# A change to a kernel

A Trainium2 kernel in Tile for eight cores. Each change is traced through the code before it is run; then its result is given, and at the end why.

## The inputs

From the reference program:

~~~python
kernel_name = 'mk_adaln_ffn_d2_seqx_r8_3965dc'
~~~

The reference program's inputs, by name, type and shape, before any split over the cores:

~~~text
x: bfloat16 [8, 128, 128]
cond_8: bfloat16 [8, 8]
L0_cond_W_base: bfloat16 [128, 128]
L0_cond_b_base: bfloat16 [128]
L0_cond_As: bfloat16 [8, 16, 128]
L0_cond_Bs: bfloat16 [8, 128, 16]
L0_ffn_router_w: bfloat16 [8, 128]
L0_ffn_w1: bfloat16 [8, 512, 128]
L0_ffn_b1: bfloat16 [8, 512]
L0_ffn_w2: bfloat16 [8, 128, 512]
L0_ffn_b2: bfloat16 [8, 128]
L1_cond_W_up: bfloat16 [8, 256, 128]
L1_cond_b_up: bfloat16 [8, 256]
L1_cond_W_gate: bfloat16 [8, 256, 128]
L1_cond_b_gate: bfloat16 [8, 256]
L1_cond_W_down: bfloat16 [8, 128, 256]
L1_cond_b_down: bfloat16 [8, 128]
L1_ffn_Wg: bfloat16 [128, 8]
L1_ffn_W1: bfloat16 [8, 128, 512]
L1_ffn_b1: bfloat16 [8, 512]
L1_ffn_W2: bfloat16 [8, 512, 128]
L1_ffn_b2: bfloat16 [8, 128]
~~~

## The kernel

This version passes the check below.

~~~python
import concourse.bass as bass
from concourse import mybir
from concourse.masks import make_identity
A = mybir.ActivationFunctionType
O = mybir.AluOpType
E = mybir.EngineType
BF = mybir.dt.bfloat16
F32 = mybir.dt.float32
ALL8 = ("core_a", "core_b", "hbm")
GROUPS = [list(range(8))]
class Late:
    def __init__(self, make, root=None, idx=None):
        self.make, self.root, self.idx, self.tile = make, root, idx, None
    def __getitem__(self, idx):
        if Late.emitting:
            return self.get()[idx]
        return Late(None, self, idx)
    def get(self):
        if self.root is not None:
            return self.root.get()[self.idx]
        if self.tile is None:
            self.tile = self.make()
        return self.tile
Late.emitting = False
def real(x):
    return x.get() if isinstance(x, Late) else x
ORDER = [
    0, 1, 2, 23, 25, 3, 4, 24, 5, 69, 26, 6, 65, 7, 27, 66, 28, 8, 9, 29, 10, 15, 11, 31, 30, 32, 70, 71, 13,
    33, 72, 16, 73, 75, 76, 74, 17, 34, 77, 14, 18, 78, 19, 35, 36, 37, 38, 39, 40, 67, 20, 102, 79, 103, 104,
    80, 81, 82, 83, 41, 84, 85, 105, 42, 93, 94, 86, 95, 106, 43, 44, 96, 97, 87, 98, 107, 99, 100, 45, 110,
    111, 88, 108, 112, 46, 113, 68, 101, 114, 90, 115, 109, 116, 89, 117, 127, 128, 129, 21, 12, 130, 47, 22,
    118, 119, 120, 131, 121, 122, 132, 48, 133, 134, 92, 135, 123, 136, 49, 137, 138, 124, 139, 141, 50, 142,
    143, 125, 149, 140, 144, 150, 126, 151, 145, 51, 152, 146, 162, 91, 52, 163, 164, 165, 147, 170, 179, 53,
    180, 181, 166, 153, 182, 171, 148, 172, 54, 221, 167, 222, 187, 183, 168, 173, 184, 223, 188, 224, 169,
    185, 189, 55, 174, 155, 190, 227, 193, 186, 194, 60, 195, 201, 228, 191, 196, 202, 203, 61, 225, 204, 207,
    197, 208, 209, 226, 210, 63, 156, 198, 157, 158, 205, 159, 160, 199, 211, 57, 256, 257, 258, 259, 200,
    212, 215, 216, 56, 217, 229, 59, 161, 213, 154, 218, 264, 214, 265, 58, 266, 267, 230, 219, 231, 176, 62,
    232, 175, 241, 177, 242, 233, 243, 64, 244, 178, 192, 235, 245, 236, 237, 206, 220, 234, 246, 238, 239,
    247, 250, 240, 249, 251, 268, 248, 252, 253, 254, 255, 269, 274, 272, 270, 260, 271, 273, 290, 275, 276,
    278, 277, 261, 280, 262, 263, 279, 283, 284, 282, 289, 281, 285, 286, 291, 287, 288, 292, 293, 294, 295,
    296, 299, 300, 297, 310, 311, 305, 301, 312, 313, 298, 315, 303, 302, 325, 326, 327, 314, 328, 304, 316,
    317, 318, 306, 307, 308, 320, 319, 321, 330, 309, 322, 355, 323, 356, 331, 357, 358, 359, 324, 360, 361,
    362, 338, 339, 334, 363, 364, 365, 329, 366, 367, 335, 368, 332, 369, 370, 371, 399, 333, 372, 373, 374,
    375, 376, 377, 378, 400, 403, 336, 337, 407, 404, 379, 380, 340, 341, 408, 342, 343, 401, 344, 345, 346,
    347, 348, 402, 349, 350, 351, 352, 381, 353, 411, 405, 406, 354, 419, 412, 415, 409, 420, 382, 383, 384,
    385, 386, 387, 388, 416, 389, 390, 391, 413, 392, 393, 394, 395, 414, 410, 396, 397, 422, 421, 423, 424,
    425, 398, 426, 427, 417, 428, 418, 429, 430, 431,
]
class Plan:
    def __init__(self):
        self.ops = []
    def op(self, eng, dur, fn, **how):
        self.ops.append(fn)
    def emit(self):
        assert sorted(ORDER) == list(range(len(self.ops)))
        for i in ORDER:
            self.ops[i]()
RELU = "AAAVAVAM"
PRE = ""
RANKS = ((0, "V", 5), (1, "V", 0), (2, "V", 5), (3, "A", 2), (4, "V", 0), (5, "A", 5), (7, "A", 0), (6, "V", 2))
HIDB = "VV"
NOUT = 2
ON_DVE = (4, 6, 7)
def input_shard_spec():
    return {"x": (ALL8, None, None), "cond_8": (ALL8, None)}
def kernel(tc, ins, outs):
    nc = tc.nc
    out = outs[0]
    ins = {k: v[tuple(slice(None) for _ in v.shape)] for k, v in ins.items()}
    with tc.sbuf_pool(name="sb", bufs=1) as P, tc.psum_pool(name="ps", bufs=1) as Q:
        def fch(t, q):
            return t[:, 256 * (q // 2) + q % 2:256 * (q // 2) + 256:2]
        def sb(name, shape, dt=BF):
            return P.tile(shape, dt, name=name)
        def ps(name, shape, bank, dt=F32):
            return Late(lambda: Q.tile(shape, dt, name=name, offset=2048 * bank))
        x_tc = sb("x_tc", [128, 128])
        wbase = sb("wbase", [128, 128])
        as_n = sb("as_n", [128, 128])
        bs_n = sb("bs_n", [128, 8, 16])
        w_er = sb("w_er", [128, 1])
        condr = sb("condr", [1, 8])
        padA = sb("padA", [128, 896])
        rw_n, b1r, b2r, bbase = padA[:, 0:128], padA[:, 128:640], padA[:, 640:768], padA[:, 768:896]
        padB = sb("padB", [128, 1152])
        B2b = sb("B2b", [128, 2, 4, 128])
        B1r, bd_r = padB[:, 0:512], padB[:, 512:640]
        bu_r, bg_r = padB[:, 640:896], padB[:, 896:1152]
        w1n = [sb(f"w1n{e}", [128, 4, 128]) for e in range(4)]
        w2n = [sb(f"w2n{e}", [128, 512]) for e in range(4)]
        wo1 = sb("wo1", [128, 2, 128])
        wo2 = sb("wo2", [128, 512])
        sd1 = sb("sd1", [128, 256])
        sd2 = sb("sd2", [128, 256])
        RW1 = sb("RW1", [128, 8, 256])
        RW2 = sb("RW2", [128, 8, 256])
        wu_n = sb("wu_n", [128, 2, 128])
        wg_n = sb("wg_n", [128, 2, 128])
        wd_n = sb("wd_n", [128, 256])
        wgs = sb("wgs", [128, 8])
        W1 = [sb(f"W1_{q}", [128, 2, 512]) for q in range(4)]
        W2 = [sb(f"W2_{q}", [128, 2, 4, 128]) for q in range(4)]
        idf = sb("idf", [128, 128], F32)
        idb = sb("idb", [128, 128])
        sel = sb("sel", [128, 8, 128])
        ones = sb("ones", [128, 128])
        LT = sb("LT", [128, 128])
        LA = sb("LA", [64, 8, 64])
        negm = sb("negm", [128, 1], F32)
        wdg = sb("wdg", [128, 2, 128], F32)
        wgd = sb("wgd", [128, 128])
        gbp = sb("gbp", [128, 128])
        warm = sb("warm", [128, 128])
        bsT = sb("bsT", [128, 128])
        weh = sb("weh", [128, 128])
        wel = sb("wel", [128, 128])
        xT = sb("xT", [128, 128])
        xch = sb("xch", [128, 128])
        xcl = sb("xcl", [128, 128])
        rwT = sb("rwT", [128, 8])
        b1c = sb("b1c", [128, 4, 8], F32)
        wT = [sb(f"wT{e}", [128, 8, 128]) for e in range(4)]
        yv = [sb(f"yv{i}", [128, 128]) for i in range(8)]
        dg = [sb(f"dg{i}", [128, 128]) for i in range(8)]
        ye = [sb(f"ye{i}", [128, 4, 128]) for i in range(2)]
        ids = sb("ids", [128, 8])
        dm = [sb(f"dm{i}", [128, 128]) for i in range(8)]
        g = sb("g", [128, 8], F32)
        gT = sb("gT", [128, 128])
        x1h = sb("x1h", [128, 128])
        x1l = sb("x1l", [128, 128])
        wuT = sb("wuT", [128, 6, 128])
        bdc = sb("bdc", [128, 1])
        hb = [sb(f"h{i}", [128, 4, 128]) for i in range(4)]
        hg = [sb(f"hg{i}", [128, 4, 128]) for i in range(8)]
        cmax = sb("cmax", [1, 8], F32)
        cidx = sb("cidx", [1, 8], mybir.dt.uint32)
        lg = sb("lg", [128, 8], F32)
        m8 = sb("m8", [128, 8], F32)
        th = sb("th", [128, 8], F32)
        ee = sb("ee", [128, 8], F32)
        em = sb("em", [128, 8], F32)
        zz = [sb(f"zz{i}", [128, 1], F32) for i in range(4)]
        sil = [sb(f"sil{j}", [128, 128], F32) for j in range(2)]
        hid = [sb(f"hid{j}", [128, 128], F32) for j in range(2)]
        hidb = [sb(f"hidb{j}", [128, 128]) for j in range(2)]
        xc1 = sb("xc1", [128, 128])
        sc = sb("sc", [128, 8], F32)
        nsc = sb("nsc", [128, 8], F32)
        G = sb("G", [128, 8], F32)
        cnt = [sb(f"cnt{e}", [128, 1], F32) for e in range(8)]
        gm = [sb(f"gm{e}", [128, 1], F32) for e in range(8)]
        ob = sb("ob", [128, 128])
        every = [sb(f"every{i}", [128 // NOUT, 1024]) for i in range(NOUT)]
        jv = [sb(f"jv{e}", [128, 1024]) for e in range(8)]
        def dummies(n, bank):
            if n:
                d = Q.tile([128, 128], F32, name="dum", offset=2048 * bank)
                for _ in range(n):
                    nc.tensor.matmul(d[:], lhsT=warm[:], rhs=warm[:], start=True, stop=True)
        plan = Plan()
        Late.emitting = False
        op = plan.op
        N1 = 0.065
        cold = [1.0]
        def mm(out, lhsT, rhs, start, stop, r, bank, n=128, w=(), f32=False, at=0.0, boost=0.0):
            def emit():
                nc.tensor.matmul(real(out), lhsT=lhsT, rhs=rhs, start=start, stop=stop, skip_group_check=True)
            op("PE", max(0.03, N1 * cold[0] * n / 128) * (4 if f32 else 1), emit, r=r, w=w, bank=bank, at=at, boost=boost)
        def tr(out, in_, ident, r, bank, n=128, at=0.0):
            op("PE", max(0.03, N1 * cold[0] * n / 128), lambda: nc.tensor.transpose(real(out), in_, ident), r=r, bank=bank, at=at)
        def act(dur, fn, r=(), w=(), bank=(), **k):
            op("ACT", dur, fn, r=r, w=w, bank=bank, **k)
        def dve(dur, fn, r=(), w=(), bank=(), **k):
            op("DVE", dur, fn, r=r, w=w, bank=bank, **k)
        def pool(dur, fn, r=(), w=(), **k):
            op("POOL", dur, fn, r=r, w=w, **k)
        V, S, T, PL = nc.vector, nc.scalar, nc.tensor, nc.gpsimd
        with tc.manual_schedule():
            V.memset(warm[:], 0.0)
            make_identity(nc, idf[:])
            V.memset(padA[:].bitcast(F32), 0.0)
            V.memset(ones[:].bitcast(F32), 0.0)
            V.memset(ones[0:1], 1.0)
            V.tensor_copy(idb[:], idf[:])
            V.memset(wo2[64:128].bitcast(F32), 0.0)
            V.memset(gbp[:].bitcast(F32), 0.0)
            V.memset(padB[:].bitcast(F32), 0.0)
            V.memset(LT[:].bitcast(F32), 0.0)
            V.memset(negm[:], -1.0)
            V.memset(negm[0:8], 0.0)
            V.memset(wdg[:], 0.0)
            V.memset(wgd[:].bitcast(F32), 0.0)
            nc.sync.dma_start(out=bs_n[:], in_=ins["L0_cond_Bs"].rearrange("e o r -> o e r"))
            S.preload_act_table_set("silu_and_others")
            S.dma_start(out=x_tc[:], in_=ins["x"][0])
            pid = S.partition_id()
            S.dma_start(out=wo1[:], in_=ins["L0_ffn_w1"][4:8].rearrange("e (h p j) c -> (e h) p j c", h=2, j=2)[bass.ds(pid, 1)].rearrange("a p j c -> p (a j) c"))
            S.dma_start(out=wo2[0:64], in_=ins["L0_ffn_w2"][4:8].rearrange("e (h c) f -> (e h) c f", h=2)[bass.ds(pid, 1)].rearrange("a c f -> c (a f)"))
            nc.sync.dma_start(out=as_n[:], in_=ins["L0_cond_As"].rearrange("e r c -> (e r) c"))
            nc.sync.dma_start(out=wbase[:], in_=ins["L0_cond_W_base"])
            PL.dma_start(out=w_er[:], in_=ins["cond_8"][0].unsqueeze(1).to_broadcast([8, 16]))
            PL.dma_start(out=condr[:], in_=ins["cond_8"])
            PL.dma_start(out=bbase[0:1], in_=ins["L0_cond_b_base"].unsqueeze(0))
            PL.dma_start(out=rw_n[0:8], in_=ins["L0_ffn_router_w"])
            PL.dma_start(out=b1r[0:8], in_=ins["L0_ffn_b1"])
            PL.dma_start(out=b2r[0:8], in_=ins["L0_ffn_b2"])
            def loads(*es):
                for e in es:
                    nc.sync.dma_start(out=w1n[e][:].rearrange("p (h j) c -> p h j c", h=2), in_=ins["L0_ffn_w1"][e].rearrange("(h p j) c -> p h j c", h=2, j=2))
                    nc.sync.dma_start(out=w2n[e][:], in_=ins["L0_ffn_w2"][e])
            loads(0, 1, 2, 3)
            share_cc = tc.collective(replica_groups=GROUPS, shared_outs=[RW1[:], RW2[:]], sems=2)
            cc1 = share_cc.__enter__()
            dummies(17, 6)
            fill = ps("fill", [128, 128], 3)
            def filler(at):
                op("PE", 0.107, lambda: nc.tensor.matmul(fill[:], lhsT=warm[:], rhs=warm[:], start=True, stop=True), bank=[3], at=at)
            for q in range(13):
                filler((2.45, 2.56, 2.67, 2.95, 3.06, 3.17, 3.28, 3.39, 3.6, 3.7, 3.8, 3.9, 4.0)[q])
            T_OWN = 4.9
            t_w = [4.45, 5.7, 6.5, 7.3]
            pool(0.52, lambda: PL.dma_start(out=wgs[:], in_=ins["L1_ffn_Wg"]), w=["wgs_"], at=4.1)
            op("Qwgs", 2.0, lambda: None, r=["wgs_"], w=["wgs"])
            pool(0.52, lambda: PL.dma_start(out=B1r[0:8], in_=ins["L1_ffn_b1"]), w=["B1r_"], at=4.1)
            op("QB1r", 2.0, lambda: None, r=["B1r_"], w=["B1r"])
            pool(0.15, lambda: PL.tensor_tensor(ids[:], idb[:, 0:8], idb[:, 8:16], O.add), w=["ids"], at=4.1)
            for q in (32, 40):
                pool(0.15, lambda q=q: PL.tensor_tensor(ids[:], ids[:], idb[:, q:q + 8], O.add), r=["ids"], w=["ids"])
            pool(0.98, lambda: PL.tensor_copy(sel[:], ids[:].unsqueeze(2).to_broadcast([128, 8, 128])), r=["ids"], w=["sel"])
            pool(0.13, lambda: PL.tensor_copy(wgd[:, 0:8], wgs[:]), r=["wgs"], w=["wgd"])
            pool(0.13, lambda: PL.tensor_copy(wgd[:, 8:16], wgs[:]), r=["wgs"], w=["wgd"])
            cold[0] = 1.65
            pt = ps("pt", [128, 256], 6, BF)
            pt2 = ps("pt2", [128, 128], 7, BF)
            tr(pt[:, 0:128], bs_n[:].rearrange("o e r -> o (e r)"), idb[:], (), [6], at=2.75)
            dve(0.19, lambda: V.tensor_scalar(bsT[:], pt[:, 0:128], w_er[:, 0:1], 2.0, O.mult, O.mult), w=["bsT"], bank=[6], at=3.15)
            tr(pt2[:], x_tc[:], idb[:], (), [7], at=2.8)
            dve(0.13, lambda: V.tensor_copy(xT[:], pt2[:]), w=["xT"], bank=[7])
            pw = ps("pw", [128, 128], 6)
            mm(pw[:], wbase[:], idb[:], True, False, (), [6], at=3.6)
            mm(pw[:], as_n[:], bsT[:], False, True, ["bsT"], [6], at=3.2)
            act(0.16, lambda: S.activation(weh[:], pw[:], A.Copy), w=["weh"], bank=[6])
            dve(0.2, lambda: V.tensor_tensor(wel[:], pw[:], weh[:], O.subtract), r=["weh"], w=["wel"], bank=[6])
            px = ps("px", [128, 128], 7)
            mm(px[:], bbase, ones[:], True, False, (), [7], at=3.65)
            mm(px[:], weh[:], xT[:], False, True, ["weh", "xT"], [7])
            act(0.16, lambda: S.activation(xch[:], px[:], A.Copy), w=["xch"], bank=[7])
            mm(px[:], wel[:], xT[:], False, True, ["wel", "xT"], [7])
            dve(0.2, lambda: V.tensor_tensor(xcl[:], px[:], xch[:], O.subtract), r=["xch"], w=["xcl"], bank=[7])
            pr = ps("pr", [128, 40], 6, BF)
            tr(pr[:, 0:8], rw_n, idb[:, 0:8], (), [6], n=8, at=4.5)
            for j in range(4):
                tr(pr[:, 8 + 8 * j:16 + 8 * j], fch(b1r, j), idb[:, 0:8], (), [6], n=8, at=4.95)
            dve(0.1, lambda: V.tensor_copy(b1c[:], pr[:, 8:40].rearrange("p (j e) -> p j e", j=4)), w=["b1c"], bank=[6])
            dve(0.07, lambda: V.tensor_copy(rwT[:], pr[:, 0:8]), w=["rwT"], bank=[6])
            def own_half():
                tp = ps("town", [128, 512], 4, BF)
                for j in range(2):
                    tr(tp[:, 128 * j:128 * j + 128], wo1[:, j], idb[:], (), [4], at=T_OWN)
                for j in range(4):
                    tr(tp[:, 256 + 64 * j:320 + 64 * j], fch(wo2, j), idb[:, 0:64], (), [4], n=64, at=T_OWN + 0.9)
                dve(0.2, lambda: V.tensor_copy(sd1[:], tp[:, 0:256]), w=["sd1"], bank=[4])
                dve(0.2, lambda: V.tensor_copy(sd2[:], tp[:, 256:512]), w=["sd2"], bank=[4])
                def share1():
                    for sem, dst, src in zip(cc1.sems, (RW1, RW2), (sd1, sd2)):
                        cc1.remote_dma_broadcast_einops(dst[:], src[:], remote_sem=sem, repeat="R p f -> S p R f")
                    for sem, dst in zip(cc1.sems, (RW1, RW2)):
                        cc1.wait_inc(sem, 16, acquire=[dst[:]])
                    share_cc.__exit__(None, None, None)
                pool(0.2, share1, r=["sd1", "sd2"], w=["shared"])
                op("Q1", 2.1, lambda: None, r=["shared"], w=["RW1"])
                pool(0.04, lambda: PL.memset(W1[0][0:1, 0, 0:2], 0.0), r=["shared"], w=["gateW"])
                op("Q1", 1.46, lambda: None, r=["RW1"], w=["RW2"])
            def transp(e):
                if e == 0:
                    ta, tb = ps("t0a", [128, 4, 128], 0, BF), ps("t0b", [128, 4, 128], 1, BF)
                    ba, bb = 0, 1
                else:
                    t = ps(f"t{e}", [128, 8, 128], e % 2, BF)
                    ta, tb, ba, bb = t[:, 0:4], t[:, 4:8], e % 2, e % 2
                for j in range(4):
                    tr(ta[:, j], w1n[e][:, j], idb[:], (), [ba], at=t_w[e])
                if e == 0:
                    dve(0.33, lambda: V.tensor_copy(wT[e][:, 0:4], ta[:]), w=["w1T0"], bank=[ba])
                for j in range(4):
                    tr(tb[:, j], fch(w2n[e], j), idb[:], (), [bb], at=t_w[e] + 0.45)
                if e == 0:
                    dve(0.33, lambda: V.tensor_copy(wT[e][:, 4:8], tb[:]), w=["w2T0"], bank=[bb])
                else:
                    dve(0.6, lambda: V.tensor_copy(wT[e][:], t[:]), w=[f"w1T{e}", f"w2T{e}"], bank=[ba])
            def up(e):
                how = RELU[e]
                if how == "M":
                    ua, ub = ps("u7a", [128, 2, 128], 1), ps("u7b", [128, 2, 128], 2)
                    uj = [ua[:, 0], ua[:, 1], ub[:, 0], ub[:, 1]]
                    bj = [1, 1, 2, 2]
                else:
                    b = (2, 3, 2, 3, 0, 3, 0, 1)[e]
                    u = ps(f"u{e}", [128, 4, 128], b)
                    uj = [u[:, j] for j in range(4)]
                    bj = [b] * 4
                pre = str(e) in PRE
                if pre:
                    for j in range(4):
                        mm(uj[j], fch(b1r, j), sel[:, e], j == 0, False, ["sel"], [bj[j]], at=4.95)
                for j in range(4):
                    if e < 4:
                        mm(uj[j], wT[e][:, j], xch[:], not pre, True, [f"w1T{e}", "xch"], [bj[j]])
                    else:
                        mm(uj[j], RW1[:, 2 * (e - 4) + j // 2, 128 * (j % 2):128 * (j % 2) + 128], xch[:], not pre, True, ["RW1", "xch"], [bj[j]])
                h = hb[e % 4]
                if pre and how == "A":
                    act(0.48, lambda: S.activation(h[:], u[:], A.Relu), w=[f"h{e % 4}.{j}" for j in range(4)], bank=[b])
                elif pre:
                    dve(0.6, lambda: V.tensor_scalar(h[:], u[:], 0.0, None, O.max), w=[f"h{e % 4}.{j}" for j in range(4)], bank=[b])
                else:
                    for j in range(4):
                        if (how == "M" and j >= 2) or how == "V":
                            dve(0.26, lambda j=j: V.tensor_scalar(h[:, j], real(uj[j]), b1c[:, j, e:e + 1], 0.0, O.add, O.max), r=["b1c"], w=[f"h{e % 4}.{j}"], bank=[bj[j]])
                        else:
                            act(0.25, lambda j=j: S.activation(h[:, j], real(uj[j]), A.Relu, bias=b1c[:, j, e:e + 1]), r=["b1c"], w=[f"h{e % 4}.{j}"], bank=[bj[j]])
            def down(e):
                b = 4 if e % 2 == 0 else 6
                y = ps(f"y{e}", [128, 128], b)
                for j in range(4):
                    if e < 4:
                        mm(y[:], hb[e % 4][:, j], wT[e][:, 4 + j], j == 0, j == 3, [f"w2T{e}", f"h{e % 4}.{j}"], [b])
                    else:
                        mm(y[:], hb[e % 4][:, j], RW2[:, 2 * (e - 4):2 * (e - 4) + 2, 64 * j:64 * j + 64], j == 0, j == 3, ["RW2", f"h{e % 4}.{j}"], [b])
                act(0.16, lambda: S.activation(yv[e][:], y[:], A.Copy), w=[f"yv{e}"], bank=[b])
            pl = ps("pl", [128, 8], 7)
            mm(pl[:], xch[:], rwT[:], True, False, ["xch", "rwT"], [7], n=8)
            mm(pl[:], xcl[:], rwT[:], False, True, ["xcl", "rwT"], [7], n=8)
            dve(0.07, lambda: V.tensor_copy(lg[:], pl[:]), w=["lg"], bank=[7])
            dve(0.08, lambda: V.max(m8[:], lg[:]), r=["lg"], w=["m8"])
            dve(0.13, lambda: V.tensor_scalar(ee[:], lg[:], m8[:, 0:1], None, O.subtract), r=["lg", "m8"], w=["ee"])
            act(0.1, lambda: S.activation(th[:], ee[:], A.Tanh, scale=0.5), r=["ee"], w=["th"])
            dve(0.07, lambda: V.tensor_scalar(ee[:], th[:], -1.0, 1.0, O.mult, O.add), r=["th"], w=["ee"])
            dve(0.12, lambda: V.reciprocal(ee[:], ee[:]), r=["ee"], w=["ee"])
            dve(0.08, lambda: V.scalar_tensor_tensor(ee[:], th[:], 1.0, ee[:], O.add, O.mult, accum_out=zz[0][:]), r=["th", "ee"], w=["ee", "z0"])
            dve(0.14, lambda: V.scalar_tensor_tensor(em[:], lg[:], m8[:, 1:2], ee[:], O.is_ge, O.mult, accum_out=zz[1][:]), r=["lg", "ee"], w=["em", "z1"])
            dve(0.07, lambda: V.scalar_tensor_tensor(zz[2][:], zz[0][:], 1e-9, zz[1][:], O.mult, O.add), r=["z0", "z1"], w=["z2"])
            dve(0.08, lambda: V.reciprocal(zz[3][:], zz[2][:]), r=["z2"], w=["z3"])
            dve(0.13, lambda: V.tensor_scalar(g[:], em[:], zz[3][:, 0:1], None, O.mult), r=["em", "z3"], w=["g"])
            pool(0.13, lambda: PL.tensor_copy(gbp[:, 0:8], g[:]), r=["g"], w=["gbp"])
            for e in range(8):
                pool(0.34, lambda e=e: PL.tensor_scalar(dg[e][:], idb[:], g[:, e:e + 1], 1.0, O.mult, O.mult), r=["g"], w=[f"dg{e}"])
            dve(0.08, lambda: V.max(cmax[:], condr[:]), w=["cmax"], at=3.45)
            dve(0.08, lambda: V.max_index(cidx[:], cmax[:], condr[:]), r=["cmax"], w=["cidx"])
            def late_loads():
                ei = nc.sync.value_load(cidx[0:1, 0:1], min_val=0, max_val=7)
                nc.sync.dma_start(out=wu_n[:], in_=ins["L1_cond_W_up"][bass.ds(ei, 1)].rearrange("a (p j) d -> p (a j) d", j=2))
                nc.sync.dma_start(out=wg_n[:], in_=ins["L1_cond_W_gate"][bass.ds(ei, 1)].rearrange("a (p j) d -> p (a j) d", j=2))
                nc.sync.dma_start(out=wd_n[:], in_=ins["L1_cond_W_down"][bass.ds(ei, 1)].rearrange("a d h -> d (a h)"))
            op("SP", 1.2, late_loads, r=["cidx"], w=["wcond"], at=5.6)
            def late_biases():
                eb = nc.sync.value_load(cidx[0:1, 0:1], min_val=0, max_val=7)
                nc.sync.dma_start(out=bu_r[0:1], in_=ins["L1_cond_b_up"][bass.ds(eb, 1)])
                nc.sync.dma_start(out=bg_r[0:1], in_=ins["L1_cond_b_gate"][bass.ds(eb, 1)])
                nc.sync.dma_start(out=bd_r[0:1], in_=ins["L1_cond_b_down"][bass.ds(eb, 1)])
            op("SP", 1.2, late_biases, r=["cidx", "wcond"], w=["bcond"])
            def expert_loads():
                for q in range(4):
                    nc.sync.dma_start(out=W1[q][:], in_=ins["L1_ffn_W1"][2 * q:2 * q + 2].rearrange("e h f -> h e f"))
                    nc.sync.dma_start(out=W2[q][:], in_=ins["L1_ffn_W2"][2 * q:2 * q + 2].rearrange("e (p j) h -> p e j h", j=4))
                nc.sync.dma_start(out=B2b[:].rearrange("p i e h -> p (i e h)"), in_=ins["L1_ffn_b2"].rearrange("e h -> (e h)").unsqueeze(0).to_broadcast([128, 1024]))
            pa = ps("pa", [128, 128], 5)
            mm(pa[:], x_tc[:], idb[:], True, False, (), [5], at=3.0)
            def comb(e):
                mm(pa[:], yv[e][:], dg[e][:], False, e == 7, [f"yv{e}", f"dg{e}"], [5])
            transp(0)
            cold[0] = 1.0
            own_half()
            op("SP", 1.0, expert_loads, r=["gateW"], w=["Wx"])
            transp(1)
            up(0)
            transp(2)
            up(1)
            down(0)
            transp(3)
            up(2)
            down(1)
            comb(0)
            t = ps("tc1", [128, 6, 128], 7, BF)
            for j in range(2):
                tr(t[:, j], wu_n[:, j], idb[:], ["wcond"], [7], at=11.1)
                tr(t[:, 2 + j], wg_n[:, j], idb[:], ["wcond"], [7], at=11.3)
                tr(t[:, 4 + j], wd_n[:, j::2], idb[:], ["wcond"], [7], at=11.5)
            dve(0.47, lambda: V.tensor_copy(wuT[:], t[:]), w=["wuT"], bank=[7])
            up(3)
            down(2)
            comb(1)
            pg = ps("pg", [128, 128], 7, BF)
            tr(pg[:], gbp[:], idb[:], ["gbp"], [7])
            dve(0.13, lambda: V.tensor_copy(gT[:], pg[:]), w=["gT"], bank=[7])
            mm(pa[:], b2r, gT[:], False, False, ["gT"], [5])
            for e in range(4, 8):
                up(e)
                down(e - 1)
                comb(e - 2)
            pd = ps("pd", [128, 3, 8], 7)
            for j in range(2):
                mm(pd[:, j], wd_n[:, j::2], wgs[:], True, True, ["wcond", "wgs"], [7], n=8, at=11.8)
            mm(pd[:, 2, 0:1], bd_r, ones[:, 0:1], True, True, ["bcond"], [7], n=1, at=12.0)
            dve(0.08, lambda: V.tensor_copy(wdg[:, :, 0:8], pd[:, 0:2]), w=["wdg"], bank=[7])
            dve(0.08, lambda: V.tensor_copy(wdg[:, :, 8:16], pd[:, 0:2]), w=["wdg"], bank=[7])
            dve(0.07, lambda: V.tensor_copy(bdc[:], pd[:, 2, 0:1]), w=["bdc"], bank=[7])
            down(7)
            comb(6)
            comb(7)
            us = {}
            def bias1(e):
                b = e if e < 4 else 7
                u = us[e] = (ps(f"v{e}", [128, 4, 128], b), b)
                for j in range(4):
                    mm(u[0][:, j], B1r[:, j::4], sel[:, e], j == 0, False, ["sel", "B1r"], [b], at=9.0)
            pu = [ps(f"pu{j}", [128, 128], (7, 6)[j]) for j in range(2)]
            pgt = ps("pgt", [128, 2, 128], 4)
            for j in range(2):
                mm(pu[j][:], bu_r[:, j::2], ones[:], True, False, ["bcond"], [(7, 6)[j]])
                mm(pgt[:, j], bg_r[:, j::2], ones[:], j == 0, False, ["bcond"], [4])
            for e in range(4):
                bias1(e)
            act(0.16, lambda: S.activation(x1h[:], pa[:], A.Copy), w=["x1h"], bank=[5])
            dve(0.2, lambda: V.tensor_tensor(x1l[:], pa[:], x1h[:], O.subtract), r=["x1h"], w=["x1l"], bank=[5])
            for q in range(2):
                for j in range(2):
                    dst, b = (pgt[:, j], 4) if q else (pu[j][:], (7, 6)[j])
                    for src, sv in (("x1h", x1h), ("x1l", x1l)):
                        mm(dst, wuT[:, 2 * q + j], sv[:], False, src == "x1l", ["wuT", src], [b])
            for j in range(2):
                act(0.16, lambda j=j: S.activation(sil[j][:], pu[j][:], A.Silu), w=[f"sil{j}", "silu"], bank=[(7, 6)[j]])
                dve(0.2, lambda j=j: V.tensor_tensor(hid[j][:], sil[j][:], pgt[:, j], O.mult), r=[f"sil{j}"], w=[f"hid{j}"], bank=[4])
            act(1.28, lambda: S.preload_act_table_set("gelu_and_others"), r=["silu"], w=["gelu"])
            bias1(4)
            for j in range(2):
                if HIDB[j] == "V":
                    dve(0.13, lambda j=j: V.tensor_copy(hidb[j][:], hid[j][:]), r=[f"hid{j}"], w=[f"hidb{j}"])
                else:
                    pool(0.2, lambda j=j: PL.tensor_copy(hidb[j][:], hid[j][:]), r=[f"hid{j}"], w=[f"hidb{j}"])
            pS = ps("pS", [128, 128], 6)
            mm(pS[:], wgd[:], bdc[:, 0:1].to_broadcast([128, 128]), True, False, ["wgd", "bdc"], [6])
            pc = ps("pc", [128, 128], 5)
            mm(pc[:], bd_r, ones[:], True, False, ["bcond"], [5])
            for j in range(2):
                mm(pS[:], wdg[:, j], hid[j][:], False, j == 1, ["wdg", f"hid{j}"], [6], f32=True)
            for j in range(2):
                mm(pc[:], wuT[:, 4 + j], hidb[j][:], False, j == 1, ["wuT", f"hidb{j}"], [5])
            dve(0.2, lambda: V.tensor_copy(LT[0:16], pS[0:16]), w=["LT"], bank=[6])
            dve(0.26, lambda: V.scalar_tensor_tensor(LT[0:16], LT[0:16], negm[0:16, 0:1], pS[0:16], O.mult, O.add), r=["LT"], w=["LT"], bank=[6])
            def gather():
                with tc.collective(replica_groups=GROUPS, shared_outs=[LA[:]], sems=1) as cc:
                    (recv,) = cc.sems
                    cc.remote_dma_broadcast_einops(LA[:], LT[0:32], remote_sem=recv, repeat="R p (h f) -> S (h p) R f", sizes=dict(h=2))
                    cc.wait_inc(recv, 16, acquire=[LA[:]])
            pool(0.2, gather, r=["LT"], w=["LAs"])
            op("Q2", 0.42, lambda: None, r=["LAs"], w=["LA"])
            act(0.16, lambda: S.activation(xc1[:], pc[:], A.Copy), r=["gelu"], w=["xc1"], bank=[5])
            yb = [ps(f"yb{i}", [128, 4, 128], 4) for i in range(2)]
            def up1(e):
                u, b = us[e]
                w = W1[e // 2][:, e % 2]
                for j in range(4):
                    mm(u[:, j], w[:, j::4], xc1[:], False, True, ["xc1"], [b])
                act(0.48, lambda: S.activation(hg[e][:], u[:], A.Gelu), r=["gelu"], w=[f"hg{e}"], bank=[b])
            def down1(e):
                y = yb[e // 4][:, e % 4]
                w = W2[e // 2][:, e % 2]
                for j in range(4):
                    mm(y, hg[e][:, j], w[:, j], e % 4 == 0 and j == 0, j == 3, [f"hg{e}"], [4])
                if e % 4 == 3:
                    i = e // 4
                    dve(0.6, lambda: V.tensor_tensor(ye[i][:], yb[i][:], B2b[:, i], O.add), w=[f"ye{i}"], bank=[4])
            po = ps("po", [128, 8], 6)
            mm(po[:], LT[:], sel[:, :, 0], True, True, ["LT", "sel"], [6], n=8)
            dve(0.07, lambda: V.tensor_copy(sc[:], po[:]), w=["sc"], bank=[6])
            pool(0.15, lambda: PL.tensor_scalar(nsc[:], sc[:], -1.0, 0.0, O.mult, O.add), r=["sc"], w=["nsc"])
            act(0.1, lambda: S.activation(G[:], sc[:], A.Tanh, scale=0.5), r=["sc", "gelu"], w=["G0"])
            pool(0.1, lambda: PL.tensor_scalar(G[:], G[:], 0.5, 0.5, O.mult, O.add), r=["G0"], w=["G"])
            def lrow(k):
                return LA[32 * k:32 * k + 32].rearrange("p r t -> p (r t)")
            def gate(e, thr):
                def go(eng):
                    eng.tensor_scalar(gm[e][:], cnt[e][:, 0:1], thr, G[:, e:e + 1], O.is_lt, O.mult)
                def dia(eng):
                    eng.tensor_scalar(dm[e][:], idb[:], gm[e][:, 0:1], 1.0, O.mult, O.mult)
                if e in ON_DVE:
                    dve(0.07, lambda: go(V), r=[f"cnt{e}", "G"], w=[f"gm{e}"])
                    if e != RANKS[-1][0]:
                        dve(0.17, lambda: dia(V), r=[f"gm{e}"], w=[f"dm{e}"])
                else:
                    pool(0.26, lambda: go(PL), r=[f"cnt{e}", "G"], w=[f"gm{e}"])
                    pool(0.34, lambda: dia(PL), r=[f"gm{e}"], w=[f"dm{e}"])
            def rank(e, how, b):
                r = ps(f"r{e}", [128, 1024], b)
                def emit():
                    for k in range(2):
                        nc.tensor.matmul(r[:, 512 * k:512 * k + 512], lhsT=sel[32 * k:32 * k + 32, e], rhs=lrow(k), start=True, stop=True)
                op("PE", 0.48, emit, r=["LA", "sel"], bank=[b, b + 1])
                if how == "V":
                    dve(1.19, lambda: V.tensor_scalar(jv[e][:], r[:], sc[:, e:e + 1], 0.0, O.is_gt, O.add, accum_out=cnt[e][:]), r=["sc"], w=[f"cnt{e}"], bank=[b, b + 1])
                    gate(e, 255.5)
                else:
                    act(1.2, lambda: S.activation(jv[e][:], r[:], A.Sign, bias=nsc[:, e:e + 1], accum_out=cnt[e][:]), r=["nsc", "gelu"], w=[f"cnt{e}"], bank=[b, b + 1])
                    gate(e, -512.0)
            def bias_up(e, b):
                u = ps(f"v{e}", [128, 4, 128], b)
                us[e] = (u, b)
                for j in range(4):
                    mm(u[:, j], B1r[:, j::4], sel[:, e], j == 0, False, ["sel", "B1r"], [b])
                up1(e)
            for e in range(5):
                up1(e)
            rank(*RANKS[0])
            rank(*RANKS[1])
            for e in range(4):
                down1(e)
            bias_up(5, 2)
            bias_up(6, 3)
            bias_up(7, 7)
            for e in range(4, 8):
                down1(e)
            for q in RANKS[2:]:
                rank(*q)
            pf = ps("pf", [128, 128], 7)
            mm(pf[:], x1h[:], idb[:], True, False, ["x1h"], [7])
            mm(pf[:], x1l[:], idb[:], False, False, ["x1l"], [7])
            es = [q[0] for q in RANKS]
            for e in es[:-1]:
                mm(pf[:], dm[e][:], ye[e // 4][:, e % 4], False, e == es[-2], [f"dm{e}", f"ye{e // 4}"], [7])
            e = es[-1]
            dve(0.26, lambda: V.scalar_tensor_tensor(ob[:], ye[e // 4][:, e % 4], gm[e][:, 0:1], pf[:], O.mult, O.add), r=[f"gm{e}", f"ye{e // 4}"], w=["ob"], bank=[7])
            Late.emitting = True
            plan.emit()
            n = 128 // NOUT
            with tc.collective(replica_groups=GROUPS, shared_outs=[t[:] for t in every], sems=NOUT) as cc:
                for i in range(NOUT):
                    cc.remote_dma_broadcast_einops(every[i][:], ob[n * i:n * i + n], remote_sem=cc.sems[i], repeat="R (a b) f -> S (R a) (b f)", sizes=dict(a=n // 8, b=8))
                for i in range(NOUT):
                    cc.wait_inc(cc.sems[i], 16, acquire=[every[i][:]])
            ov = out.rearrange("r (h a b) f -> h r a (b f)", h=NOUT, b=8)
            for i in range(NOUT):
                nc.sync.dma_start(out=ov[i], in_=every[i][:])
~~~

## The check

Each version is built for the chip and then run in the instruction-level simulator with its race detector on. The run must end, and the outputs must be finite and agree with the reference within bounds. A version can fail by a data race, a semaphore race, a deadlock, NaN or inf, wrong values, a read of memory that it has not written, or a refusal by the build. The simulator fills memory that was never written with NaN and refuses most reads of bytes that still belong to an earlier tile. Tile gives a tile its slot at its first write; tiles of one tag take their slots in the order in which the code first writes them, while other ready work may be reordered; a deadlock over slots is found when the kernel is built.

## Change 1, to the kernel above

~~~diff
--- before.py
+++ after.py
@@ -25,26 +25,25 @@
 def real(x):
     return x.get() if isinstance(x, Late) else x
 ORDER = [
-    0, 1, 2, 23, 25, 3, 4, 24, 5, 69, 26, 6, 65, 7, 27, 66, 28, 8, 9, 29, 10, 15, 11, 31, 30, 32, 70, 71, 13,
-    33, 72, 16, 73, 75, 76, 74, 17, 34, 77, 14, 18, 78, 19, 35, 36, 37, 38, 39, 40, 67, 20, 102, 79, 103, 104,
-    80, 81, 82, 83, 41, 84, 85, 105, 42, 93, 94, 86, 95, 106, 43, 44, 96, 97, 87, 98, 107, 99, 100, 45, 110,
-    111, 88, 108, 112, 46, 113, 68, 101, 114, 90, 115, 109, 116, 89, 117, 127, 128, 129, 21, 12, 130, 47, 22,
-    118, 119, 120, 131, 121, 122, 132, 48, 133, 134, 92, 135, 123, 136, 49, 137, 138, 124, 139, 141, 50, 142,
-    143, 125, 149, 140, 144, 150, 126, 151, 145, 51, 152, 146, 162, 91, 52, 163, 164, 165, 147, 170, 179, 53,
-    180, 181, 166, 153, 182, 171, 148, 172, 54, 221, 167, 222, 187, 183, 168, 173, 184, 223, 188, 224, 169,
-    185, 189, 55, 174, 155, 190, 227, 193, 186, 194, 60, 195, 201, 228, 191, 196, 202, 203, 61, 225, 204, 207,
-    197, 208, 209, 226, 210, 63, 156, 198, 157, 158, 205, 159, 160, 199, 211, 57, 256, 257, 258, 259, 200,
-    212, 215, 216, 56, 217, 229, 59, 161, 213, 154, 218, 264, 214, 265, 58, 266, 267, 230, 219, 231, 176, 62,
-    232, 175, 241, 177, 242, 233, 243, 64, 244, 178, 192, 235, 245, 236, 237, 206, 220, 234, 246, 238, 239,
-    247, 250, 240, 249, 251, 268, 248, 252, 253, 254, 255, 269, 274, 272, 270, 260, 271, 273, 290, 275, 276,
-    278, 277, 261, 280, 262, 263, 279, 283, 284, 282, 289, 281, 285, 286, 291, 287, 288, 292, 293, 294, 295,
-    296, 299, 300, 297, 310, 311, 305, 301, 312, 313, 298, 315, 303, 302, 325, 326, 327, 314, 328, 304, 316,
-    317, 318, 306, 307, 308, 320, 319, 321, 330, 309, 322, 355, 323, 356, 331, 357, 358, 359, 324, 360, 361,
-    362, 338, 339, 334, 363, 364, 365, 329, 366, 367, 335, 368, 332, 369, 370, 371, 399, 333, 372, 373, 374,
-    375, 376, 377, 378, 400, 403, 336, 337, 407, 404, 379, 380, 340, 341, 408, 342, 343, 401, 344, 345, 346,
-    347, 348, 402, 349, 350, 351, 352, 381, 353, 411, 405, 406, 354, 419, 412, 415, 409, 420, 382, 383, 384,
-    385, 386, 387, 388, 416, 389, 390, 391, 413, 392, 393, 394, 395, 414, 410, 396, 397, 422, 421, 423, 424,
-    425, 398, 426, 427, 417, 428, 418, 429, 430, 431,
+    0, 1, 2, 33, 31, 3, 34, 4, 5, 32, 6, 7, 73, 35, 74, 36, 39, 8, 37, 9, 13, 10, 11, 38, 40, 78, 79, 21, 41,
+    80, 14, 25, 81, 83, 26, 84, 15, 82, 42, 85, 86, 43, 88, 44, 45, 46, 47, 75, 27, 48, 87, 110, 111, 16, 28,
+    112, 113, 89, 49, 90, 91, 92, 50, 93, 101, 102, 114, 22, 51, 94, 52, 103, 104, 23, 115, 105, 106, 53, 107,
+    24, 95, 108, 116, 118, 119, 54, 120, 109, 117, 76, 135, 136, 121, 96, 122, 123, 124, 29, 137, 138, 30, 97,
+    125, 55, 12, 98, 17, 127, 139, 126, 128, 18, 129, 56, 130, 19, 140, 141, 142, 20, 143, 131, 100, 144, 145,
+    146, 57, 132, 147, 149, 58, 150, 157, 133, 148, 151, 152, 158, 134, 77, 159, 153, 59, 160, 154, 170, 60,
+    171, 172, 173, 155, 99, 187, 61, 188, 189, 174, 161, 190, 178, 179, 156, 180, 175, 229, 230, 195, 191,
+    176, 196, 192, 231, 177, 232, 181, 193, 197, 62, 182, 201, 63, 202, 203, 194, 235, 204, 163, 209, 67, 233,
+    210, 205, 198, 215, 234, 216, 71, 217, 206, 218, 164, 199, 165, 166, 207, 70, 167, 219, 168, 211, 212,
+    208, 223, 220, 224, 64, 225, 169, 65, 213, 226, 221, 66, 237, 227, 236, 238, 162, 222, 239, 68, 184, 249,
+    250, 183, 185, 69, 240, 251, 252, 186, 243, 241, 244, 72, 245, 200, 214, 253, 228, 242, 246, 257, 247,
+    254, 248, 255, 258, 256, 259, 261, 260, 262, 263, 265, 264, 266, 267, 268, 269, 271, 270, 280, 273, 272,
+    275, 279, 274, 281, 277, 278, 282, 283, 284, 276, 285, 286, 289, 290, 287, 305, 306, 291, 307, 308, 288,
+    320, 293, 310, 292, 315, 311, 309, 312, 294, 313, 295, 300, 301, 302, 303, 314, 296, 297, 298, 325, 299,
+    350, 326, 304, 356, 357, 351, 358, 359, 352, 329, 360, 353, 354, 378, 327, 330, 355, 328, 321, 322, 323,
+    316, 317, 318, 382, 324, 379, 319, 386, 331, 332, 383, 333, 334, 335, 336, 337, 338, 339, 340, 341, 387,
+    342, 343, 344, 380, 345, 346, 347, 348, 381, 390, 384, 398, 385, 391, 349, 394, 388, 399, 361, 362, 363,
+    364, 365, 366, 367, 395, 368, 369, 370, 392, 371, 372, 373, 374, 393, 375, 376, 401, 402, 389, 403, 404,
+    377, 405, 406, 396, 400, 407, 397, 408, 409, 410,
 ]
 class Plan:
     def __init__(self):
@@ -84,7 +83,10 @@
         rw_n, b1r, b2r, bbase = padA[:, 0:128], padA[:, 128:640], padA[:, 640:768], padA[:, 768:896]
         padB = sb("padB", [128, 1152])
         B2b = sb("B2b", [128, 2, 4, 128])
-        B1r, bd_r = padB[:, 0:512], padB[:, 512:640]
+        bd_r = padB[:, 512:640]
+        B1q = sb("B1q", [128, 128])
+        RA = [sb(f"RA{i}", [128, 4, 128]) for i in range(2)]
+        ra4 = [sb(f"ra4{i}", [128, 4]) for i in range(2)]
         bu_r, bg_r = padB[:, 640:896], padB[:, 896:1152]
         w1n = [sb(f"w1n{e}", [128, 4, 128]) for e in range(4)]
         w2n = [sb(f"w2n{e}", [128, 512]) for e in range(4)]
@@ -222,12 +224,18 @@
             t_w = [4.45, 5.7, 6.5, 7.3]
             pool(0.52, lambda: PL.dma_start(out=wgs[:], in_=ins["L1_ffn_Wg"]), w=["wgs_"], at=4.1)
             op("Qwgs", 2.0, lambda: None, r=["wgs_"], w=["wgs"])
-            pool(0.52, lambda: PL.dma_start(out=B1r[0:8], in_=ins["L1_ffn_b1"]), w=["B1r_"], at=4.1)
+            pool(0.52, lambda: PL.dma_start(out=B1q[:], in_=ins["L1_ffn_b1"].rearrange("e (j p) -> (e j) p", j=4).unsqueeze(0).to_broadcast([4, 32, 128])), w=["B1r_"], at=4.1)
             op("QB1r", 2.0, lambda: None, r=["B1r_"], w=["B1r"])
             pool(0.15, lambda: PL.tensor_tensor(ids[:], idb[:, 0:8], idb[:, 8:16], O.add), w=["ids"], at=4.1)
             for q in (32, 40):
                 pool(0.15, lambda q=q: PL.tensor_tensor(ids[:], ids[:], idb[:, q:q + 8], O.add), r=["ids"], w=["ids"])
             pool(0.98, lambda: PL.tensor_copy(sel[:], ids[:].unsqueeze(2).to_broadcast([128, 8, 128])), r=["ids"], w=["sel"])
+            for i in range(2):
+                c = 16 * i
+                pool(0.155, lambda i=i, c=c: PL.tensor_tensor(ra4[i][:], idb[:, c:c + 4], idb[:, c + 36:c + 40], O.add), w=[f"ra{i}"], at=4.1)
+                for q in (72, 108):
+                    pool(0.155, lambda i=i, c=c, q=q: PL.tensor_tensor(ra4[i][:], ra4[i][:], idb[:, c + q:c + q + 4], O.add), r=[f"ra{i}"], w=[f"ra{i}"])
+                pool(0.5, lambda i=i: PL.tensor_copy(RA[i][:], ra4[i][:].unsqueeze(2).to_broadcast([128, 4, 128])), r=[f"ra{i}"], w=[f"RA{i}"])
             pool(0.13, lambda: PL.tensor_copy(wgd[:, 0:8], wgs[:]), r=["wgs"], w=["wgd"])
             pool(0.13, lambda: PL.tensor_copy(wgd[:, 8:16], wgs[:]), r=["wgs"], w=["wgd"])
             cold[0] = 1.65
@@ -363,7 +371,7 @@
             def expert_loads():
                 for q in range(4):
                     nc.sync.dma_start(out=W1[q][:], in_=ins["L1_ffn_W1"][2 * q:2 * q + 2].rearrange("e h f -> h e f"))
-                    nc.sync.dma_start(out=W2[q][:], in_=ins["L1_ffn_W2"][2 * q:2 * q + 2].rearrange("e (p j) h -> p e j h", j=4))
+                    nc.sync.dma_start(out=W2[q][:], in_=ins["L1_ffn_W2"][2 * q:2 * q + 2].rearrange("e (j p) h -> p e j h", j=4))
                 nc.sync.dma_start(out=B2b[:].rearrange("p i e h -> p (i e h)"), in_=ins["L1_ffn_b2"].rearrange("e h -> (e h)").unsqueeze(0).to_broadcast([128, 1024]))
             pa = ps("pa", [128, 128], 5)
             mm(pa[:], x_tc[:], idb[:], True, False, (), [5], at=3.0)
@@ -410,18 +418,20 @@
             comb(6)
             comb(7)
             us = {}
-            def bias1(e):
-                b = e if e < 4 else 7
-                u = us[e] = (ps(f"v{e}", [128, 4, 128], b), b)
-                for j in range(4):
-                    mm(u[0][:, j], B1r[:, j::4], sel[:, e], j == 0, False, ["sel", "B1r"], [b], at=9.0)
+            def biases(es, banks):
+                for e, b in zip(es, banks):
+                    us[e] = (ps(f"v{e}", [128, 4, 128], b), b)
+                def emit():
+                    for e in es:
+                        k = 32 * (e % 4)
+                        nc.tensor.matmul(us[e][0].get()[:], lhsT=B1q[k:k + 32], rhs=RA[e // 4][k:k + 32], start=True, stop=False, skip_group_check=True)
+                op("PE", 0.48, emit, r=["B1r"] + [f"RA{e // 4}" for e in es], bank=banks, at=8.0)
             pu = [ps(f"pu{j}", [128, 128], (7, 6)[j]) for j in range(2)]
             pgt = ps("pgt", [128, 2, 128], 4)
             for j in range(2):
                 mm(pu[j][:], bu_r[:, j::2], ones[:], True, False, ["bcond"], [(7, 6)[j]])
                 mm(pgt[:, j], bg_r[:, j::2], ones[:], j == 0, False, ["bcond"], [4])
-            for e in range(4):
-                bias1(e)
+            biases((0, 1, 2, 3), (0, 1, 2, 3))
             act(0.16, lambda: S.activation(x1h[:], pa[:], A.Copy), w=["x1h"], bank=[5])
             dve(0.2, lambda: V.tensor_tensor(x1l[:], pa[:], x1h[:], O.subtract), r=["x1h"], w=["x1l"], bank=[5])
             for q in range(2):
@@ -433,7 +443,7 @@
                 act(0.16, lambda j=j: S.activation(sil[j][:], pu[j][:], A.Silu), w=[f"sil{j}", "silu"], bank=[(7, 6)[j]])
                 dve(0.2, lambda j=j: V.tensor_tensor(hid[j][:], sil[j][:], pgt[:, j], O.mult), r=[f"sil{j}"], w=[f"hid{j}"], bank=[4])
             act(1.28, lambda: S.preload_act_table_set("gelu_and_others"), r=["silu"], w=["gelu"])
-            bias1(4)
+            biases((4, 5), (7, 4))
             for j in range(2):
                 if HIDB[j] == "V":
                     dve(0.13, lambda j=j: V.tensor_copy(hidb[j][:], hid[j][:]), r=[f"hid{j}"], w=[f"hidb{j}"])
@@ -462,7 +472,7 @@
                 u, b = us[e]
                 w = W1[e // 2][:, e % 2]
                 for j in range(4):
-                    mm(u[:, j], w[:, j::4], xc1[:], False, True, ["xc1"], [b])
+                    mm(u[:, j], w[:, 128 * j:128 * j + 128], xc1[:], False, True, ["xc1"], [b])
                 act(0.48, lambda: S.activation(hg[e][:], u[:], A.Gelu), r=["gelu"], w=[f"hg{e}"], bank=[b])
             def down1(e):
                 y = yb[e // 4][:, e % 4]
@@ -504,21 +514,15 @@
                 else:
                     act(1.2, lambda: S.activation(jv[e][:], r[:], A.Sign, bias=nsc[:, e:e + 1], accum_out=cnt[e][:]), r=["nsc", "gelu"], w=[f"cnt{e}"], bank=[b, b + 1])
                     gate(e, -512.0)
-            def bias_up(e, b):
-                u = ps(f"v{e}", [128, 4, 128], b)
-                us[e] = (u, b)
-                for j in range(4):
-                    mm(u[:, j], B1r[:, j::4], sel[:, e], j == 0, False, ["sel", "B1r"], [b])
-                up1(e)
-            for e in range(5):
+            for e in range(6):
                 up1(e)
             rank(*RANKS[0])
             rank(*RANKS[1])
             for e in range(4):
                 down1(e)
-            bias_up(5, 2)
-            bias_up(6, 3)
-            bias_up(7, 7)
+            biases((6, 7), (2, 3))
+            up1(6)
+            up1(7)
             for e in range(4, 8):
                 down1(e)
             for q in RANKS[2:]:
~~~

### Trace

**Step 1. The diff in order.**
- `ORDER`: a permutation of 0..410 instead of 0..431.
- `B1r` (8 rows of `padB`) is replaced by `B1q` [128,128]; `RA` 2×[128,4,128] and `ra4` 2×[128,4] are added.
- The `L1_ffn_b1` DMA goes to all of `B1q`, its source broadcast to [4,32,128].
- Eight Pool ops build `ra4` and `RA`.
- W2's load goes from `(p j)` to `(j p)`.
- `bias1` becomes `biases`: one K=32, N=512 matmul per expert, in banks 0-3, then 7 and 4.
- `up1` slices W1 columns contiguously.
- `bias_up` goes; `biases((6, 7), (2, 3))` comes; expert 5 moves from bank 2 to bank 4.

**Step 2. Does the op count match `ORDER`?** Added: 2×(1+2+1)=8 Pool ops. Removed: experts 0-3 go from 16 matmul ops to 1 (−15), expert 4 from 4 and experts 5-7 from 12 to two ops in all (−14). 432+8−29=411, so `assert sorted(ORDER) == list(range(len(self.ops)))` holds. The new numbers needed below are: `B1q` DMA 15, `ra4[0]` 21-23, `RA[0]` 24, `ra4[1]` 25-27, `RA[1]` 28, `biases` 260, 276 and 350, `up1(0..5)` 295-324, ranks 325 and 329, `down1(0..3)` 333-348, `ye0` 349, `up1(6)` 351-355, `up1(7)` 356-360, `down1(4..7)` 361-376, `ye1` 377, later ranks from 378, `pf` 401, `ob` 410.

**Step 3. Does the selector pick the right row?** `B1q` partition 32k+4e+j holds `b1[e, 128j:128j+128]`. `RA[0][p, j]` is 1 at p = j, 36+j, 72+j, 108+j.
- e=0: k=0, wanted row 0+j. Match.
- e=2: k=64, wanted 64+8+j = 72+j. Match.
- e=3: 96+12+j = 108+j. Match.
- e=4, with c=16: wanted 16+j. Match.
- e=7: 96+28+j = 124+j, and c+108 = 124. The slice `idb[:, 124:128]` ends exactly at the edge.

Other ones in the same 32-row block: for e=1 rows 32..63 contain only 36..39. So out[p, j, t] = b1[e, 128j+p], one term each.

**Step 4. Is the hidden index the same everywhere?** `w[:, 128 * j:128 * j + 128]` gives hidden 128j+p, the bias gives 128j+p, and W2 `"e (j p) h -> p e j h"` gives W2[e, 128j+p]. `down1` pairs `hg[e][:, j]` with `w[:, j]`. The three permutations agree. No other reader of W1, W2 or `B1r` survives. For the W2 DMA, the e step of 65536 is 4 × the j step of 16384, so the source is effectively three-dimensional with 256-byte runs.

**Step 5. Is the `B1q` DMA shape acceptable?** Source [4,32,128] meets destination [128,128]. Both have 16384 elements in the same order. The `w_er` load has the same split, [8,16] into 128 partitions. The destination as printed is `B1q[:]`, stepping partitions only in dim 0, so the warning about later dims stepping partitions is not met. Every one of the 128 rows is written before 260.

**Step 6. Are the Pool builds ordered?** `ORDER` has 21, 25, 26, 15, 27, 28, 22, 23, 24, so each chain 21→22→23→24 and 25→26→27→28 is kept. `idb` is written before the plan. Each Pool op reads and writes the same partitions, SBUF only, and Tile supplies the semaphores. `ids` 17, 18, 19 and `sel` 20 come before 290 and 325, the first readers of `sel`.

**Step 7. Are the banks free at each new bias tile?** A new PSUM tile issued before the old one's last reader would be fatal.
- 260, banks 0-3: u6 reads 219-222, u7a 233-234, u7b 235-236 and u5 205-208 all precede it.
- 276, banks 7 and 4: `pu0`'s reader 271 and `pgt`'s readers 272 and 274 precede it (274, ..., 284, 276).
- 350, banks 2 and 3: Gelu 309 and 314 precede it (314, 296, 297, 298, 325, 299, 350).
- `yb0` in bank 4 starts at 333; v5's Gelu is 324, listed before 379, 319, 386. `yb1` at 361 follows 349.
- Rank 329 in banks 0-1 follows 299 and 304; 382 in banks 2-3 follows 355 and 360; `pf` at 401 in bank 7 follows 319.
- Ranks in banks 5-6: 325 follows 289 and 291; 378 follows 326; 390 follows 379. Then 398 follows 383, 386 follows 330, and 394 follows 387.

**Step 8. Did the rest of the reordered list break a read?** Samples where reuse is tight: 235 writes `hb[3]` chunk 2 after its reader 197; 233 after 195; 234 after 196; 236 after 198. 157 (y1, bank 6) follows `pr`'s readers 49 and 50. 127 (bank 3) follows the last filler 12. 100 follows gate 98. Comb 162 follows 139 and 65; 186 follows 185. At the end 405 follows 381, 406 follows 385, 407 follows 389 and 377, 409 follows 397, 410 follows 400. All hold.

**Step 9. Is the accumulation flag sound?** The bias matmul writes all 512 columns of its own bank on 128 partitions with `start=True`; the four `up1` matmuls use `start=False`. The Trainium skill's PSUM page has `first_mm` clear the whole bank over the written quadrants, and nothing else opens a group there before the Gelu.

**Step 10. Are K=32 operands at partitions 64 and 96 legal, and do row tiles collide?** Both operands start at the same k, and the TensorE page allows starts 0/32/64/96. Within one `biases` call the different row tiles target distinct banks: 0,1,2,3; 7,4; 2,3. Each call is one N=512 output, exactly 2 KiB. The close pair is 350's e=7 (rows 96-127, bank 3) followed by 356 (rows 0-127, bank 3). The warning concerns concurrent different row tiles of one tiling mode; here the second matmul spans the first's row group, and the TensorE page has matmuls complete in program order. The two cannot run side by side on disjoint row groups, as the warning requires.

**Step 11. Tables and space.** Silu 271 and 273 precede preload 275; Gelu and `xc1` follow it. SBUF grows by about 2.3 KiB per partition, which is small.

**Step 12. Weighing.** No fault was found. The riskiest new access is the K=32 matmul at partitions 64 and 96, followed by full-height accumulation in the same bank; `lhsT=B1q[k:k + 32], rhs=RA[e // 4][k:k + 32]` keeps matching legal starts with one bank per expert. The next risk is v5 in bank 4, closed by 324 standing before 333. The version is expected to pass.

Verdict before the run: it passes the check (chance of passing: 80 in 100).

### Result

The version passed the check.

## Why change 1 passed

A near version read memory that it had not written, or went out of bounds:

~~~text
concourse.bass_interp.WorkerFailure: Worker process crashed during simulation: 1 (exit code 1), 2 (exit code 1), 3 (exit code 1), 4 (exit code 1), 5 (exit code 1), 6 (exit code 1), 7 (exit code 1), 8 (exit code 1)
Worker 1 raised ValueError: B1q_109: access pattern [[4096, 4], [1, 4096]] at element offset 0, with 2-byte elements, spans bytes [0, 8192) of each partition, counted from the tensor's first byte there, but the tensor's bytes there are [0, 256). On trn2 a run past the end does not wrap into the next partition: it lands on whatever is allocated after the tensor in the same one. Keep the access inside the tensor, or allocate one tensor that covers the whole range
[cut]
~~~

From that version to this one (the hunks that bear on the fault; one other is left out):

~~~diff
--- before.py
+++ after.py
@@ -225,5 +225,5 @@
             pool(0.52, lambda: PL.dma_start(out=wgs[:], in_=ins["L1_ffn_Wg"]), w=["wgs_"], at=4.1)
             op("Qwgs", 2.0, lambda: None, r=["wgs_"], w=["wgs"])
-            pool(0.52, lambda: PL.dma_start(out=B1q[:].rearrange("(k r) p -> k r p", k=4), in_=ins["L1_ffn_b1"].rearrange("e (j p) -> (e j) p", j=4).unsqueeze(0).to_broadcast([4, 32, 128])), w=["B1r_"], at=4.1)
+            pool(0.52, lambda: PL.dma_start(out=B1q[:], in_=ins["L1_ffn_b1"].rearrange("e (j p) -> (e j) p", j=4).unsqueeze(0).to_broadcast([4, 32, 128])), w=["B1r_"], at=4.1)
             op("QB1r", 2.0, lambda: None, r=["B1r_"], w=["B1r"])
             pool(0.15, lambda: PL.tensor_tensor(ids[:], idb[:, 0:8], idb[:, 8:16], O.add), w=["ids"], at=4.1)
~~~

The near version broke at the `B1q` load. Every row of `B1q` must be written, because `lhsT=B1q[k:k + 32]` contracts 32 partitions at k = 0, 32, 64 and 96. The source is three-dimensional, [4, 32, 128], with a broadcast leading 4.

This version writes `out=B1q[:]`, whose dim 0 steps one row over 128 partitions, so the data reaches all of them.

The near version wrote `B1q[:].rearrange("(k r) p -> k r p", k=4)`. Its dim 0 stepped 32 rows, 32 × 128 = 4096 elements, and its later dim stepped whole partitions. The message shows that pattern: `[[4096, 4], [1, 4096]]`, spanning bytes [0, 8192) of a partition where the tensor owns [0, 256). The rule is in the Trainium skill's DMA page: partitions come from dim 0 alone, and later steps stay inside that partition. The message states the consequence: a run past the row's end lands on whatever is allocated after the tensor there.

The rest holds because `RA` selects row 32(e % 4)+4e+j, and because `w[:, 128 * j:128 * j + 128]` and `"e (j p) h -> p e j h"` use the same hidden index 128j+p as the bias.

The trace in hindsight. The forecast was right. Step 5 decided it: the destination steps partitions only in dim 0, and the run confirms that the builder accepts the [4, 32, 128] source against it. Steps 3 and 4 recount correctly, and the pass settles their index agreement.

Step 8 holds on a recount, "100 follows gate 98" included: op 98 is the Pool `memset` of `W1[0]` that writes `gateW`, and op 100 is `expert_loads`, which reads it. Two wordings are loose, and nothing rested on them: in step 1 `B1r` is `padB[:, 0:512]`, all 128 rows, of which the DMA fills 8; in step 10 one `biases` call emits an N=512 matmul per expert, not one output.

Step 10's argument about matmuls of different row tiles sharing bank 3 (350, then 356) passed in the simulator, which does not settle the chip; chip behaviour is not run. The 411 count and the bank order are settled for the checker.

To carry over. When a DMA fills SBUF from a broadcast source with more dims, check that the destination pattern steps partitions only in dim 0; splitting the partition dim to match the source's shape sends data past the row's end.
